# A change to a kernel

A Trainium2 kernel in raw Bass. Each change is traced through the code before it is run; then its result is given, and at the end why.

## The inputs

From the reference program:

~~~python
kernel_name = 'mk_seq_preln_d1_jaxref_r4_cf9b87'
~~~

The reference program's inputs, by name, type and shape:

~~~text
L0_attn_input_tensor: float32 [4, 1024, 256]
L0_attn_ln_gamma: float32 [256]
L0_attn_ln_beta: float32 [256]
L0_attn_W_in: float32 [256, 1160]
L0_attn_b_in: float32 [1160]
L0_attn_A_log: float32 [8]
L0_attn_D_skip: float32 [8]
L0_attn_dt_bias: float32 [8]
L0_attn_W_out: float32 [512, 256]
L0_attn_b_out: float32 [256]
L0_ffn_Wr: float32 [8, 256]
L0_ffn_br: float32 [8]
L0_ffn_Wl1: float32 [8, 256, 1024]
L0_ffn_bl1: float32 [8, 1024]
L0_ffn_Wl2: float32 [8, 512, 256]
L0_ffn_bl2: float32 [8, 256]
L0_ffn_biases_N: float32 [8]
~~~

## The kernel

This version passes the check below. Parts that the changes do not touch are left out, as marked.

~~~python
from contextlib import ExitStack
import concourse.bass as bass
from concourse import mybir
ALU = mybir.AluOpType
ACT = mybir.ActivationFunctionType
# ... lines 6 to 11 stand in the diff
P = 128
D = 256
DK = D // P
INNER = 512
FB = INNER // P
HEADS = 8
HD = INNER // HEADS
STATE = 64
PROJ = 2 * INNER + 2 * STATE + HEADS
BATCH, SEQ = 4, 1024
TOKENS = BATCH * SEQ
CHUNKS = TOKENS // P
CPS = SEQ // P
GC = 4
GT_ = GC * P
EPS = 1e-5
NE = 8
HID = 512
TOPK = 2
# ... lines 31 to 36 stand in the diff
GROUP_PRODUCTS = ["u0", "u1", "bd", "cb", "z0", "cum", "z1", "z2", "z3"]
RING = len(GROUP_PRODUCTS)
class Steps:
    def __init__(self, eng, sem, base=0, per_round=0, r=0):
        self.eng, self.sem, self.base, self.per_round, self.r, self.n = eng, sem, base, per_round, r, 0
    def did(self, ins):
        self.n += 1
        ins.then_inc(self.sem, 1)
        return self.n
    def wait(self, n=None):
        n = self.n if n is None else n
        self.eng.wait_ge(self.sem, self.per_round * self.r + (self.base + n) if self.per_round else self.base + n)
    def link(self, ins):
        self.wait(self.did(ins))
def wait_here(eng, scratch):
    eng.tensor_tensor(scratch[:, 0:1], scratch[:, 1:2], scratch[:, 1:2], ALU.add)
def split_matmul(pe, dst, lhs, rhs, start, stop):
# ... lines 54 to 60 stand in the diff
            return c.enter_context(nc.sbuf_tensor(name, shape, dt))
        consts = {
            "ident": sb("ident", [P, P]), "le": sb("le", [P, P]), "gt": sb("gt", [P, P]),
            "lt": sb("lt", [P, P]), "ones": sb("ones", [P, P]), "half": sb("half", [P, 8]),
        }
        scores = sb("scores", [P, CHUNKS, NE])
# ... lines 67 to 83 stand in the diff
        return ctx.enter_context(nc.sbuf_tensor(name, shape, dt))
    def sem(name):
        return ctx.enter_context(nc.semaphore(name))
    def bank(name):
        return ctx.enter_context(nc.psum_tensor(name, [P, 512], F32))
    ident, le, gt, lt, ones, half = (consts[k] for k in ("ident", "le", "gt", "lt", "ones", "half"))
    winp = [sb(f"win_{n}", [P, DK, PROJ], F32R) for n in ("high", "low")]
    wouts = sb("wouts", [P, FB, D])
    win_bd = sb("win_bd", [P, DK, STATE + HEADS])
    gtr = sb("gtr", [P, P], F32R)
# ... lines 94 to 101 left out
    scratch, scratched = sb("scratch", [1, 2]), sem("scratched")
# ... lines 103 to 108 left out
    utp = [sb(f"ut_{n}", [P, 2, DK, GT_], F32R) for n in ("high", "low")]
# ... lines 110 to 115 left out
    aap = [sb(f"aa_{n}", [P, 2, GC, HEADS], F32R) for n in ("high", "low")]
# ... lines 117 to 120 left out
    segr = [sb(f"segr_{n}", [P, HEADS, P], F32R) for n in ("high", "low")]
# ... lines 122 to 128 left out
    px, pg, py, po = bank("px"), bank("pg"), bank("py"), bank("po")
    raw = sil[:].rearrange("p a f t -> p (a f t)")
    win_raw = raw[:, 0:DK * PROJ].rearrange("p (d n) -> p d n", d=DK)
    c_const, c_load, masks = sem("c_const"), sem("c_load"), sem("masks")
    cleared, nega_ready, high_ready, parts_ready, ul_ready = (
        sem(n) for n in ("cleared", "nega_ready", "high_ready", "parts_ready", "ul_ready"))
    x_in, xp_stored, xf_stored = ([sem(f"{n}{k}") for k in range(2)] for n in ("x_in", "xp_stored", "xf_stored"))
    stats1, rstd1, x1_ready, xr_ready, stats2, rstd2, u0_ready = (
        sem(n) for n in ("stats1", "rstd1", "x1_ready", "xr_ready", "stats2", "rstd2", "u0_ready"))
    a_full, a_free, bd_ready, sp_ready, a_ready, sil_ready = (
        sem(n) for n in ("a_full", "a_free", "bd_ready", "sp_ready", "a_ready", "sil_ready"))
    segr_ready, seg_full, l_ready, g_full, gm_ready, m_ready = (
        sem(n) for n in ("segr_ready", "seg_full", "l_ready", "g_full", "gm_ready", "m_ready"))
    x_full, xs_ready, dtx_ready, wx_ready, dxs_ready = (
        sem(n) for n in ("x_full", "xs_ready", "dtx_ready", "wx_ready", "dxs_ready"))
    n_full, st_ready, yi_full, ye_full, y_ready, yt_full, gate_ready, o_full, xp_ready = (
        sem(n) for n in ("n_full", "st_ready", "yi_full", "ye_full", "y_ready", "yt_full", "gate_ready", "o_full",
                         "xp_ready"))
    stats3, rstd3, xf_ready, xft_full, xft_ready, sc_full, sc_ready = (
        sem(n) for n in ("stats3", "rstd3", "xf_ready", "xft_full", "xft_ready", "sc_full", "sc_ready"))
    dve_did, act_did, pool_did = sem("dve_did"), sem("act_did"), sem("pool_did")
# ... lines 150 to 163 left out
    def here(n, end):
# ... lines 165 to 169 left out
    def _(sp):
        def load_x(g_dram, half_):
            sp.dma_start(xi[:, half_], g_dram).then_inc(x_in[half_], 16)
# ... lines 173 to 175 left out
        for dst, src in ((gams[:], gam), (bets[:], bet), (win_raw, win), (bzs[:], bz), (bcbs[:], bcb),
# ... lines 177 to 179 left out
            sp.dma_start(dst, src).then_inc(c_load, 16)
        load_x(xg_dram[1], 1)
        sp.wait_ge(cleared, 1)
        sp.dma_start(zero_rows, wx[:, 0, 0:D]).then_inc(c_const, 16)
        def body(s, last):
            for c in range(CPS + 2):
                if c % GC == 0 and c < CPS and not last:
                    g = c // GC
                    sp.wait_ge(xr_ready, gcnt(s, g))
                    load_x(xg_dram[bass.ds(2 * s + (g + 2), 1)].rearrange("a p c d -> (a p) c d"), g)
                if 1 <= c <= CPS:
                    n = c - 1
                    sp.wait_ge(xp_ready, cnt(s, n))
                    sp.dma_start(out[bass.ds(s * SEQ + n * P, P), :], xp[:, par(n)]) \
                        .then_inc(xp_stored[par(n)], 16)
                    sp.wait_ge(xf_ready, cnt(s, n))
                    sp.dma_start(xf_dram[bass.ds(s * SEQ + n * P, P), :], xf[:, par(n)]) \
                        .then_inc(xf_stored[par(n)], 16)
# ... lines 198 to 200 left out
        for k in range(2):
            sp.wait_ge(xp_stored[k], 16 * (CHUNKS // 2 + 1))
            sp.wait_ge(xf_stored[k], 16 * (CHUNKS // 2 + 1))
        sp.wait_ge(c_const, 16)
    @block.gpsimd
    def _(pool):
        steps0 = Steps(pool, masks)
        pool.memset(wx[:, 0, 0:D], 0.0).then_inc(cleared, 1)
# ... lines 209 to 211 left out
        for t, op, base, mult, step, fill in ((ident, ALU.not_equal, 0, 1, -1, 1.0), (le, ALU.is_ge, 0, -1, 1, 0.0),
                                              (gt, ALU.is_gt, 0, 1, -1, 0.0), (lt, ALU.is_gt, 0, -1, 1, 0.0)):
# ... lines 214 to 216 left out
        def rstd(dst, src, n, ready, value, done):
            pool.wait_ge(ready, value)
            pool.tensor_tensor(dst, src, half[:, 0:n], ALU.pow).then_inc(done, 1)
        def residual(s, g, steps, a, b):
# ... lines 221 to 223 left out
            ins = pool.tensor_tensor(xr[:, h, a:b], xr[:, h, a:b],
                                     bouts[:].unsqueeze(1).to_broadcast([P, b - a, D]), ALU.add)
            if b == GC:
                ins.then_inc(xr_ready, 1)
        def segment(s, n):
# ... lines 229 to 232 left out
            for part in range(2):
                ins = pool.tensor_tensor(segr[part][:], le[:].unsqueeze(1).to_broadcast([P, HEADS, P]),
                                         aap[part][:, h, k].bitcast(F32).unsqueeze(2).to_broadcast([P, HEADS, P]),
                                         ALU.mult)
            ins.then_inc(segr_ready, 1)
# ... lines 238 to 290 left out
    def _(act):
# ... lines 292 to 299 left out
        act.activation(nega[:], alogs[:], ACT.Exp).then_inc(nega_ready, 1)
        act.wait_ge(act_did, 1)
        act.activation(winp[0][:], win_raw, ACT.Identity).then_inc(high_ready, 1)
        act.wait_ge(masks, 10)
        act.activation(gtr[:], gt[:], ACT.Identity).then_inc(high_ready, 1)
        def group(s, g, parts):
            h = g % 2
            for k, what in enumerate(GROUP_PRODUCTS):
# ... lines 308 to 310 left out
                if what != "bd":
                    act.wait_ge(a_full, gcnt(s, g - 1, RING) + (k + 1))
                if what in ("u0", "u1"):
                    d = int(what[1])
                    act.activation(ut[:, d], src[:], ACT.Identity, bias=bets[:, d:d + 1],
                                   scale=gams[:, d:d + 1])
                    act.activation(utp[0][:, h, d], src[:], ACT.Identity, bias=bets[:, d:d + 1],
                                   scale=gams[:, d:d + 1]).then_inc(a_free, 1)
                elif what == "bd":
# ... lines 320 to 323 left out
                    act.activation(spe[:], spa[:], ACT.Exp, scale=-1.0).then_inc(act_did, 1)
# ... lines 325 to 333 left out
                else:
                    f = int(what[1])
                    act.wait_ge(sil_ready, gcnt(s, g - 1, FB) + (f + 1))
# ... lines 337 to 354 left out
        def step(s, c, end):
            k, g = c % GC, c // GC + 1
            def place(name):
                if group_here(g, end):
                    group(s, g, [what for what in PLACES[k].get(name, ()) if what != "bd"])
# ... lines 360 to 379 left out
    def _(dve):
# ... lines 381 to 385 left out
        def stats(src, ve, mv, steps, done):
# ... lines 387 to 392 left out
            dve.tensor_scalar(ve[:], mv[:, :, 1], EPS, None, ALU.add).then_inc(done, 1)
        def normalise(dst, src, mv, rs, done):
            for k in range(GC):
                ins = dve.tensor_scalar(dst[:, k], src[:, k], mv[:, k, 0:1], rs[:, k:k + 1], ALU.subtract, ALU.mult)
            ins.then_inc(done, 1)
# ... lines 398 to 407 left out
        def second_norm(s, g):
            dve.wait_ge(rstd2, gcnt(s, g))
            if not (isinstance(s, int) and 2 * s + g == 0):
                dve.wait_ge(a_full, gcnt(s, g - 2, RING) + 2)
# ... lines 412 to 417 left out
        def steps_dt(s, g, steps):
# ... lines 419 to 424 left out
            dve.tensor_tensor(aap[1][:, h], aa[:, h], aap[0][:, h].bitcast(F32), ALU.subtract).then_inc(a_ready, 1)
        def by_token(s, g):
            n = GC * (STATE + HEADS)
            dve.wait_ge(a_full, gcnt(s, g - 1, RING) + (GROUP_PRODUCTS.index("bd") + 1))
            dve.tensor_tensor(bd[:, g % 2], pa[0][:, 0:n].rearrange("p (c n) -> p c n", c=GC),
                              bdts[:].unsqueeze(1).to_broadcast([P, GC, STATE + HEADS]), ALU.add).then_inc(bd_ready, 1)
# ... lines 431 to 434 left out
        def inner_x(s, n):
            dve.wait_ge(x_full, cnt(s, n))
            dve.tensor_tensor(xs[:, par(n)], px[:], bxs[:], ALU.add).then_inc(xs_ready, 1)
        def masked(s, n):
            dve.wait_ge(g_full, cnt(s, n))
            dve.tensor_tensor(gm[:, par(n)], pg[:, 0:P], le[:], ALU.mult).then_inc(gm_ready, 1)
        def mixing(s, n):
            dve.wait_ge(gm_ready, cnt(s, n))
            dve.wait_ge(l_ready, cnt(s, n))
            dve.tensor_tensor(lm[:, par(n)], lm[:, par(n)],
                              gm[:, par(n)].unsqueeze(1).to_broadcast([P, HEADS, P]), ALU.mult).then_inc(m_ready, 1)
        def state(s, n, steps):
# ... lines 447 to 456 left out
            dve.tensor_tensor(new, new, pg[0:STATE, :], ALU.add).then_inc(st_ready, 1)
        def gate(s, n):
            h, k = gpar(n)
            dve.wait_ge(yt_full, cnt(s, n))
            dve.wait_ge(sil_ready, gcnt(s, n // GC, FB) + 2)
            dve.tensor_tensor(gT[:, par(n)].rearrange("p (f t) -> p f t", f=FB),
                              py[:].rearrange("p (f t) -> p f t", f=FB), sil[:, h, :, k * P:(k + 1) * P], ALU.mult) \
                .then_inc(gate_ready, 1)
        def residual(s, n, steps):
# ... lines 466 to 468 left out
            dve.tensor_tensor(xp[:, par(n)], po[:, 0:D], xr[:, h, k], ALU.add).then_inc(xp_ready, 1)
# ... lines 470 to 474 left out
            dve.tensor_scalar(ve3[:], mv3[:, 1:2], EPS, None, ALU.add).then_inc(stats3, 1)
# ... lines 476 to 480 left out
        def output(s, n, steps):
# ... lines 482 to 485 left out
            if n % CPS:
# ... lines 487 to 491 left out
                dve.tensor_tensor(yy, yy, ya[:], ALU.add).then_inc(y_ready, 1)
            else:
                dve.tensor_tensor(yy, py[:], dxs[:, par(n)], ALU.add).then_inc(y_ready, 1)
        steps = Steps(dve, dve_did)
        dve.wait_ge(high_ready, 1)
        dve.tensor_tensor(winp[1][:], win_raw, winp[0][:].bitcast(F32), ALU.subtract).then_inc(parts_ready, 1)
# ... lines 498 to 561 left out
    def _(pe):
# ... lines 563 to 565 left out
        def group(s, g, parts):
            h = g % 2
            for k, what in enumerate(GROUP_PRODUCTS):
                if what not in parts:
                    continue
                dst = pa[k % 2]
                pe.wait_ge(a_free, gcnt(s, g - 1, RING) + max(k + 1, 2))
                if what in ("u0", "u1"):
                    d = int(what[1])
                    pe.wait_ge(u0_ready, gcnt(s, g))
                    for c in range(GC):
                        ins = pe.transpose(dst[:, c * P:(c + 1) * P], u0[:, c, d * P:(d + 1) * P], ident[:])
                elif what == "bd":
                    pe.wait_ge(a_free, gcnt(s, g - 1, RING) + 4)
                    n0 = STATE + HEADS
                    for c in range(GC):
                        for d in range(DK):
                            ins = pe.matmul(dst[:, c * n0:(c + 1) * n0], ut[:, d, c * P:(c + 1) * P], win_bd[:, d],
                                            start=d == 0, stop=d == DK - 1)
                elif what == "cb":
                    pe.wait_ge(ul_ready, gcnt(s, g, 2))
                    for d in range(DK):
                        ins = split_matmul(pe, dst[:], [w[:, d, 2 * INNER:2 * INNER + 2 * STATE] for w in winp],
                                           [u[:, h, d] for u in utp], d == 0, d == DK - 1)
                elif what == "cum":
                    pe.wait_ge(a_ready, gcnt(s, g))
                    n = GC * HEADS
                    for j, m in enumerate((le, gt, ones)):
                        ins = pe.matmul(dst[:, j * n:(j + 1) * n], m[:], aa[:, h].rearrange("p c n -> p (c n)"),
                                        start=True, stop=True)
                else:
                    f = int(what[1])
                    for d in range(DK):
                        ins = split_matmul(pe, dst[:], [w[:, d, f * P:(f + 1) * P] for w in winp],
                                           [u[:, h, d] for u in utp], d == 0, d == DK - 1)
                ins.then_inc(a_full, 1)
        def inner_x(s, n):
# ... lines 603 to 605 left out
            for d in range(DK):
                ins = split_matmul(pe, px[:], [u[:, h, d, k * P:(k + 1) * P] for u in utp],
                                   [w[:, d, INNER:2 * INNER] for w in winp], d == 0, d == DK - 1)
            ins.then_inc(x_full, 1)
        def segment_sums(s, n):
# ... lines 611 to 615 left out
            for j in range(2):
                for part in (1, 0):
                    ins = pe.matmul(ps[j][:], gtr[:], segr[part][:, 4 * j:4 * j + 4].rearrange("p h i -> p (h i)"),
                                    start=part == 1, stop=part == 0)
            ins.then_inc(seg_full, 1)
# ... lines 621 to 634 left out
        def transposed(s, n):
            pe.wait_ge(y_ready, cnt(s, n))
            for f in range(FB):
                ins = pe.transpose(py[:, f * P:(f + 1) * P], y[:, par(n), f * P:(f + 1) * P], ident[:])
            ins.then_inc(yt_full, 1)
        def out_proj(s, n):
# ... lines 641 to 643 left out
            for f in range(FB):
                ins = pe.matmul(po[:, 0:D], gT[:, par(n), f * P:(f + 1) * P], wouts[:, f], start=f == 0,
                                stop=f == FB - 1)
            ins.then_inc(o_full, 1)
        def within(s, n):
# ... lines 649 to 652 left out
            for hh in range(HEADS):
                ins = pe.matmul(py[:, hh * HD:(hh + 1) * HD], lm[:, par(n), hh], dtx[:, par(n), hh * HD:(hh + 1) * HD],
                                start=True, stop=True)
            ins.then_inc(yi_full, 1)
# ... lines 657 to 662 left out
        def turn_xf(s, n, exps):
# ... lines 664 to 666 left out
            for d in range(DK):
                ins = pe.transpose(ps[0][:, d * P:(d + 1) * P], xf[:, par(n), d * P:(d + 1) * P], ident[:])
            ins.then_inc(xft_full, 1)
        def router(s, n):
            pe.wait_ge(xft_ready, s * CPS + (n + 2))
            for d in range(DK):
                ins = pe.matmul(ps[1][:, 0:NE], xft[:, par(n), d], wrs[:, d], start=d == 0, stop=d == DK - 1)
            ins.then_inc(sc_full, 1)
# ... lines 675 to 679 left out
        def step(s, c, end):
            k, g = c % GC, c // GC + 1
            def place(name):
                if group_here(g, end):
                    group(s, g, PLACES[k].get(name, ()))
            if here(c, end) and c % CPS != CPS - 1:
                new_state(s, c)
            if here(c + 1, end):
                inner_x(s, c + 1)
            place("first")
            if here(c + 1, end):
# ... lines 691 to 699 stand in the diff
                turn_xf(s, c - 2, c + 1 if here(c + 1, end) else CPS - 1)
            place("b")
            if here(c - 2, end):
                router(s, c - 2)
            if here(c + 1, end):
                within(s, c + 1)
                if (c + 1) % CPS:
                    across(s, c + 1)
            place("c")
        for c in FIRST:
            step(0, c, False)
        with pe.Fori(0, BATCH - 1) as s:
            for c in ROUND:
                step(s, c, False)
        for c in ROUND:
# ... lines 715 to 727 stand in the diff
    top, wts, biased, cand = sb("top", [P, CHUNKS]), sb("wts", te), sb("biased", te), sb("cand", te)
    pick = sb("pick", [P, TOPK, CHUNKS, NE])
    order = sb("order", [P, NE])
    val = sb("val", [P, TOPK, CHUNKS])
# ... lines 732 to 773 stand in the diff
                                        (iota_r[:], [[1, P]], 0, 0), (iota_t[:], [[1, TILES]], 0, 0),
                                        (token1[:], [[0, TOPK], [P, CHUNKS]], 1, 1), (spare[:], [[0, 1]], TOKENS + 1, 1)):
            pool.iota(t, pattern=pattern, base=start, channel_multiplier=mult,
# ... lines 777 to 791 stand in the diff
        do = steps.link
        def per_chunk(t):
            return t.unsqueeze(2).to_broadcast(te)
        def per_expert(t):
            return t[:].unsqueeze(1).to_broadcast(te)
        dve.wait_ge(b_in, 16)
        do(dve.tensor_copy(eb3[:, 0], ebs[:]))
        do(dve.tensor_tensor(eb_rest[:], ebs[:], eb3[:, 0], ALU.subtract))
        do(dve.tensor_copy(eb3[:, 1], eb_rest[:]))
        do(dve.tensor_tensor(eb_rest[:], eb_rest[:], eb3[:, 1], ALU.subtract))
        dve.tensor_copy(eb3[:, 2], eb_rest[:]).then_inc(b_out, 1)
        dve.wait_ge(rows_in, 32)
        do(dve.tensor_tensor(scores[:], scores[:], per_expert(brs), ALU.add))
        do(dve.tensor_reduce(top[:], scores[:], AX_X, ALU.max))
        dve.tensor_tensor(wts[:], scores[:], per_chunk(top[:]), ALU.subtract).then_inc(e_in, 1)
        do(dve.tensor_tensor(biased[:], scores[:], per_expert(bns), ALU.add))
        dve.wait_ge(iotas, 7)
# ... lines 809 to 816 left out
        dve.tensor_tensor(chosen[:], pick[:, 0], pick[:, 1], ALU.add).then_inc(chosen_ready, 1)
        dve.wait_ge(e_out, 1)
# ... lines 819 to 824 left out
        do(dve.tensor_tensor(total[:], val[:, 0], val[:, 1], ALU.add))
        do(dve.reciprocal(total[:], total[:]))
        do(dve.tensor_tensor(val[:], val[:], total[:].unsqueeze(1).to_broadcast([P, TOPK, CHUNKS]), ALU.mult))
        dve.wait_ge(counted, 1)
        do(dve.tensor_copy(before[0][:], pt[:, 0:CHUNKS * NE].rearrange("p (c e) -> p c e", e=NE)))
        src, far = 0, 1
        while far < CHUNKS:
            a, b = before[src], before[1 - src]
            steps.did(dve.tensor_copy(b[:, 0:far], a[:, 0:far]))
# ... lines 834 to 842 stand in the diff
            a, b = upto[s2], upto[1 - s2]
            steps.did(dve.tensor_copy(b[:, 0:far], a[:, 0:far]))
            do(dve.tensor_tensor(b[:, far:], a[:, far:], a[:, 0:NE - far], ALU.add))
            s2, far = 1 - s2, 2 * far
        last_tile = upto[s2]
        do(dve.tensor_tensor(base[:], last_tile[:], tiles[:], ALU.subtract))
        do(dve.tensor_tensor(slot[:], upto_chunk[:], pt[:, 0:CHUNKS * NE].rearrange("p (c e) -> p c e", e=NE),
                             ALU.subtract))
        do(dve.tensor_tensor(slot[:], slot[:], pr[:, 0:CHUNKS * NE].rearrange("p (c e) -> p c e", e=NE), ALU.add))
        do(dve.scalar_tensor_tensor(slot[:], per_expert(base), float(P), slot[:], ALU.mult, ALU.add))
        for k in range(TOPK):
            do(dve.tensor_tensor(cand[:], slot[:], pick[:, k], ALU.mult))
            do(dve.tensor_reduce(slots[:, k], cand[:], AX_X, ALU.add))
        flat = slots[:].rearrange("p k c -> p (k c)")
        do(dve.tensor_copy(slot_i[:], flat))
        do(dve.tensor_scalar(tile_i[:], slot_i[:], P.bit_length() - 1, None, ALU.arith_shift_right))
# ... lines 859 to 874 stand in the diff
        do(dve.tensor_scalar(tab["expert"][:, 0:TILES], ex_f[:], float(NE - 1), None, ALU.min))
        dve.wait_ge(tabled, CHOICES)
        do(dve.tensor_copy(named[:], pr[:, 0:2 * TILES].rearrange("p (j t) -> p j t", j=2)))
        do(dve.tensor_copy(tab["weight"][:], named[:, 1]))
        do(dve.tensor_scalar(tab["gather"][:, 0:TILES], named[:, 0], 1.0, 0.0, ALU.subtract, ALU.max))
        do(dve.tensor_scalar(empty[:], named[:, 0], 0.0, spare[:], ALU.is_equal, ALU.mult))
        do(dve.scalar_tensor_tensor(dest[:], named[:, 0], 1.0, empty[:], ALU.subtract, ALU.add))
        do(dve.tensor_copy(tab["scatter"][:], dest[:]))
    @block.tensor
    def _(pe):
        flat = chosen[:].rearrange("p c e -> p (c e)")
# ... lines 886 to 898 stand in the diff
        return ctx.enter_context(nc.semaphore(name))
    def bank(name):
        return ctx.enter_context(nc.psum_tensor(name, [P, 512], F32))
    ident = consts["ident"]
    ones3 = sb("ones3", [3, P], BF16)
    scratch, scratched = sb("scratch_pool", [1, 2]), sem("scratched_pool")
# ... lines 905 to 921 stand in the diff
    ROUNDS = TILES // UNROLL
    @block.gpsimd
    def _(pool):
        pool.memset(scratch[:], 0.0).then_inc(scratched, 1)
        pool.wait_ge(scratched, 1)
        def gather(i, j):
            k = j % UNROLL
            pool.tensor_copy(ig[:, k:k + 1], tab["gather"][:, bass.ds(UNROLL * i + j, 1)]).then_inc(ig_ready, 1)
            pool.wait_ge(ig_ready, UNROLL * i + (j + 1))
            wait_here(pool, scratch)
            pool.indirect_dma_start(xg[:, k], None, xf_dram, bass.IndirectOffsetOnAxis(ap=ig[:, k:k + 1], axis=0)) \
                .then_inc(gathered[k], 16)
        for j in range(AHEAD):
            gather(0, j)
        def body(i, last):
            for j in range(UNROLL):
                if not last or j + AHEAD < UNROLL:
                    pool.wait_ge(xt_full, UNROLL * i + (j + 1))
                    gather(i, j + AHEAD)
                pool.tensor_copy(isc[:, j % 2:j % 2 + 1], tab["scatter"][:, bass.ds(UNROLL * i + j, 1)]) \
                    .then_inc(is_ready, 1)
                pool.wait_ge(is_ready, UNROLL * i + (j + 1))
                pool.wait_ge(yw_ready, UNROLL * i + (j + 1))
                if not (isinstance(i, int) and i == 0 and j == 0):
                    pool.wait_ge(added, 16 * UNROLL * i + 16 * j)
                wait_here(pool, scratch)
                pool.indirect_dma_start(out, bass.IndirectOffsetOnAxis(ap=isc[:, j % 2:j % 2 + 1], axis=0),
                                        yw[:, j % 2], None, compute_op=ALU.add).then_inc(added, 16)
        body(0, False)
        with pool.Fori(1, ROUNDS - 1) as i:
            body(i, False)
        body(ROUNDS - 1, True)
        pool.wait_ge(added, 16 * TILES)
# ... lines 955 to 969 stand in the diff
        def body(i, last):
            for j in range(UNROLL):
                if not last or j + 2 < UNROLL:
                    xt_copy(i, j + 2)
                if not last or j + 1 < UNROLL:
                    tanh(i, j + 1)
                ht_copy(i, j)
        with act.Fori(0, ROUNDS - 1) as i:
            body(i, False)
        body(ROUNDS - 1, True)
# ... lines 980 to 989 stand in the diff
        def weigh(i, j):
            b = j % 2
            dve.tensor_copy(wt[:, b:b + 1], tab["weight"][:, bass.ds(UNROLL * i + j, 1)]).then_inc(wt_ready, 1)
            dve.wait_ge(wt_ready, UNROLL * i + (j + 1))
            dve.wait_ge(y_full, UNROLL * i + (j + 1))
# ... lines 995 to 1005 stand in the diff
            body(i, False)
        body(ROUNDS - 1, True)
    @block.tensor
    def _(pe):
        pe.sem_inc(xt_full, 1)
        pe.wait_ge(ones_ready, 1)
        def transpose_x(i, j, guard=True):
# ... lines 1013 to 1019 stand in the diff
        def expert(i, j):
            return pe.value_load(tab["expert"][0:1, bass.ds(UNROLL * i + j, 1)], min_val=0, max_val=NE - 1)
        def up(i, j, half, guard=True):
            b = j % 2
# ... lines 1024 to 1042 stand in the diff
        def down(i, j):
            b = j % 2
            e = expert(i, j)
# ... lines 1046 to 1055 stand in the diff
        up(0, 0, 1, guard=False)
        transpose_x(0, 1)
        def body(i, last):
            for j in range(UNROLL):
                if not last or j + 2 < UNROLL:
                    transpose_x(i, j + 2)
                more, guard = not last or j + 1 < UNROLL, not (isinstance(i, int) and i == 0 and j == 0)
                if more:
                    up(i, j + 1, 0, guard)
                transpose_h(i, j)
                if more:
                    up(i, j + 1, 1, guard)
                down(i, j)
# ... lines 1069 to 1072 left out
def kernel(**inputs):
# ... lines 1074 to 1076 left out
    def arr(name):
        return np.asarray(inputs["L0_" + name])
    def blocks(w):
        return w.reshape(-1, P, w.shape[-1]).transpose(1, 0, 2)
    b_in, w_in = arr("attn_b_in"), arr("attn_W_in")
    n_b = 2 * INNER
    w_in = np.concatenate([w_in[:, :n_b], w_in[:, n_b + STATE:n_b + 2 * STATE], w_in[:, n_b:n_b + STATE],
                           w_in[:, n_b + 2 * STATE:]], axis=1)
    laid = {
        "x": arr("attn_input_tensor").reshape(TOKENS, D),
        "win": blocks(w_in), "wout": blocks(arr("attn_W_out")),
        "gam": arr("attn_ln_gamma").reshape(DK, P).T, "bet": arr("attn_ln_beta").reshape(DK, P).T,
        "bz": b_in[:INNER].reshape(FB, P).T,
        "bcb": np.concatenate([b_in[n_b + STATE:n_b + 2 * STATE], b_in[n_b:n_b + STATE]]).reshape(2 * STATE, 1),
        "bx": b_in[INNER:n_b].reshape(1, INNER),
        "bdt": np.concatenate([b_in[n_b:n_b + STATE], b_in[PROJ - HEADS:]]).reshape(1, -1),
# ... lines 1093 to 1100 stand in the diff
    nc = bacc.Bacc("TRN2", target_bir_lowering=False, num_devices=1)
    aps = {k: nc.dram_tensor("in_" + k, v.shape, mybir.dt.from_np(v.dtype), kind="ExternalInput").ap()
           for k, v in laid.items()}
    out = nc.dram_tensor("out_rows", (TOKENS + P, D), F32, kind="ExternalOutput").ap()
    build(nc, out=out, **aps)
    r = run_bass_kernel_spmd(nc, [{"in_" + k: v for k, v in laid.items()}], core_ids=[0])
    return r.results[0]["out_rows"][:TOKENS].reshape(BATCH, SEQ, D)
~~~

## The check

Each version is built for the chip and then run in the instruction-level simulator with its race detector on. The run must end, and the outputs must be finite and agree with the reference within bounds. A version can fail by a data race, a semaphore race, a deadlock, NaN or inf, wrong values, a read of memory that it has not written, or a refusal by the build. The simulator fills memory that was never written with NaN and refuses most reads of bytes that still belong to an earlier tile.

## Change 1, to the kernel above

~~~diff
--- before.py
+++ after.py
@@ -6,6 +6,7 @@
 F32 = mybir.dt.float32
 F32R = mybir.dt.float32r
 BF16 = mybir.dt.bfloat16
+F16 = mybir.dt.float16
 I32 = mybir.dt.int32
 U32 = mybir.dt.uint32
 AX_X = mybir.AxisListType.X
@@ -31,6 +32,12 @@
 CHOICES = TOPK * CHUNKS
 TILES = (TOPK * TOKENS + NE * (P - 1)) // P + 1
 EB = 2 * HID + D
+EW1 = DK * 2 * HID
+EW = EW1 + FB * D
+PIECE = EW // 2
+PIECES = NE * EW // PIECE
+RAWS = 3
+LOW = 64.0
 UNROLL = 4
 AHEAD = 3
 TPAD = TILES + AHEAD + 1
@@ -54,7 +61,7 @@
     pe.matmul(dst, lhs[1], rhs[0], start=start, stop=False)
     pe.matmul(dst, lhs[0], rhs[1], start=False, stop=False)
     return pe.matmul(dst, lhs[0], rhs[0], start=False, stop=stop)
-def build(nc, x, win, wout, gam, bet, bz, bcb, bx, bdt, alog, dskip, dtb, bout, wr, br, bn, w1, w2, eb, out):
+def build(nc, x, win, wout, gam, bet, bz, bcb, bx, bdt, alog, dskip, dtb, bout, wr, br, bn, we, eb, out):
     xf_dram = nc.dram_tensor("xf_dram", (TOKENS, D), F32, kind="Internal").ap()
     with ExitStack() as ctx:
         def sb(name, shape, dt=F32, c=ctx):
@@ -67,17 +74,16 @@
         with ExitStack() as c:
             mamba(nc, c, consts, scores, xf_dram, x, win, wout, gam, bet, bz, bcb, bx, bdt, alog, dskip, dtb,
                   bout, wr, out)
-        w1s = sb("w1s", [P, NE, DK, 2 * HID])
-        w2s = sb("w2s", [P, NE, FB, D])
+        wh, wl = sb("wh", [P, NE * EW], F32R), sb("wl", [P, NE * EW], F16)
         b3 = sb("b3", [3, NE * EB], BF16)
         tab = {
             "gather": sb("gather", [P, TPAD], U32), "scatter": sb("scatter", [P, TILES], U32),
             "weight": sb("weight", [P, TILES]), "expert": sb("expert", [1, TPAD], I32),
         }
         with ExitStack() as c:
-            route(nc, c, consts, scores, tab, w1s, w2s, b3, w1, w2, eb, br, bn)
+            route(nc, c, consts, scores, tab, wh, wl, b3, we, eb, br, bn)
         with ExitStack() as c:
-            experts(nc, c, consts, tab, w1s, w2s, b3, xf_dram, out)
+            experts(nc, c, consts, tab, wh, wl, b3, xf_dram, out)
 def mamba(nc, ctx, consts, scores, xf_dram, x, win, wout, gam, bet, bz, bcb, bx, bdt, alog, dskip, dtb, bout,
           wr, out):
     def sb(name, shape, dt=F32):
@@ -691,9 +697,9 @@
                 segment_sums(s, c + 1)
             if here(c, end):
                 transposed(s, c)
-            place("a")
             if here(c + 1, end):
                 scores_cb(s, c + 1)
+            place("a")
             if here(c - 1, end):
                 out_proj(s, c - 1)
             if here(c - 2, end):
@@ -715,13 +721,14 @@
             step(BATCH - 1, c, True)
 PLACES = [{}, {"first": ["u0", "u1"], "a": ["bd"]}, {"a": ["cb"], "b": ["z0"], "c": ["cum"]},
           {"a": ["z1"], "b": ["z2"], "c": ["z3"]}]
-def route(nc, ctx, consts, scores, tab, w1s, w2s, b3, w1, w2, eb, br, bn):
+def route(nc, ctx, consts, scores, tab, wh, wl, b3, we, eb, br, bn):
     def sb(name, shape, dt=F32):
         return ctx.enter_context(nc.sbuf_tensor(name, shape, dt))
     def sem(name):
         return ctx.enter_context(nc.semaphore(name))
     lt, ones = consts["lt"], consts["ones"]
     te = [P, CHUNKS, NE]
+    raw = sb("raw", [P, RAWS, PIECE])
     brs, bns = sb("brs", [P, NE]), sb("bns", [P, NE])
     ebs, eb_rest, eb3 = sb("ebs", [P, NE * EB // P]), sb("eb_rest", [P, NE * EB // P]), \
         sb("eb3", [P, 3, NE * EB // P], BF16)
@@ -732,42 +739,45 @@
     total = sb("total", [P, CHUNKS])
     chosen = sb("chosen", te)
     before = [sb("before0", te), sb("before1", te)]
-    many, iota_k = sb("many", [P, NE, CHUNKS]), sb("iota_k", [P, CHUNKS])
+    many, iota_k = cand[:].rearrange("p c e -> p (c e)").rearrange("p (e c) -> p e c", e=NE), \
+        sb("iota_k", [P, CHUNKS])
     tiles = sb("tiles", [P, NE])
     upto = [sb("upto0", [P, NE]), sb("upto1", [P, NE])]
     base = sb("base", [P, NE])
-    slot, slots = sb("slot", te), sb("slots", [P, TOPK, CHUNKS])
+    slot, slots = biased, sb("slots", [P, TOPK, CHUNKS])
     slot_i, tile_i, row_i = (sb(n, [P, CHOICES], I32) for n in ("slot_i", "tile_i", "row_i"))
     tile_f, row_f = sb("tile_f", [P, CHOICES]), sb("row_f", [P, CHOICES])
     iota_r, iota_t = sb("iota_r", [P, P]), sb("iota_t", [P, TILES])
     token1 = sb("token1", [P, TOPK, CHUNKS])
     spare = sb("spare", [P, 1])
-    hot_t = sb("hot_t", [P, CHOICES, 2, TILES])
     RINGS = 4
+    hot_t = sb("hot_t", [P, RINGS, 2, TILES])
     hot_r = sb("hot_r", [P, RINGS, P])
     named = sb("named", [P, 2, TILES])
     empty, dest = sb("empty", [P, TILES]), sb("dest", [P, TILES])
     ex_t, ex_f = sb("ex_t", [1, TILES, NE]), sb("ex_f", [1, TILES])
     pr = ctx.enter_context(nc.psum_tensor("pr", [P, 512], F32))
     pt = ctx.enter_context(nc.psum_tensor("pt", [P, 512], F32))
-    rows_in, loaded, w_in, b_in, b_out, iotas, e_in, e_out, chosen_ready, counted = (
-        sem(n) for n in ("rows_in", "r_loaded", "w_in", "b_in", "b_out", "iotas", "e_in", "e_out", "chosen_ready", "counted"))
-    onehot, tabled, did, w_ready, id_ready, tf_ready = (
-        sem(n) for n in ("onehot", "tabled", "route_did", "w_ready", "id_ready", "tf_ready"))
+    w_in = [sem(f"w_in{k}") for k in range(RAWS)]
+    wh_ready, rest_ready, wl_ready = sem("wh_ready"), sem("rest_ready"), sem("wl_ready")
+    rows_in, loaded, b_in, b_out, iotas, e_in, e_out, chosen_ready, counted = (
+        sem(n) for n in ("rows_in", "r_loaded", "b_in", "b_out", "iotas", "e_in", "e_out", "chosen_ready", "counted"))
+    onehot, tabled, did = sem("onehot"), sem("tabled"), sem("route_did")
     block = ctx.enter_context(nc.Block())
     @block.sync
     def _(sp):
         sp.dma_start(brs[:], br[0].partition_broadcast(P)).then_inc(rows_in, 16)
         sp.dma_start(bns[:], bn[0].partition_broadcast(P)).then_inc(rows_in, 16)
         sp.dma_start(ebs[:], eb).then_inc(b_in, 16)
-        for e in range(NE):
-            sp.dma_start(w1s[:, e], w1[:, e]).then_inc(w_in, 16)
-            sp.dma_start(w2s[:, e], w2[:, e]).then_inc(w_in, 16)
-        sp.wait_ge(b_out, 1)
-        for k in range(3):
-            sp.dma_start(b3[k:k + 1, :], eb3[:, k]).then_inc(loaded, 16)
+        for n in range(PIECES):
+            if n >= RAWS:
+                sp.wait_ge(wl_ready, n - RAWS + 1)
+            sp.dma_start(raw[:, n % RAWS], we[:, n * PIECE:(n + 1) * PIECE]).then_inc(w_in[n % RAWS], 16)
+            if n == RAWS:
+                sp.wait_ge(b_out, 1)
+                for k in range(3):
+                    sp.dma_start(b3[k:k + 1, :], eb3[:, k]).then_inc(loaded, 16)
         sp.wait_ge(loaded, 16 * 3)
-        sp.wait_ge(w_in, 16 * 2 * NE)
     @block.gpsimd
     def _(pool):
         for t, pattern, start, mult in ((order[:], [[-1, NE]], NE, 0), (iota_k[:], [[P, CHUNKS]], 0, 0),
@@ -777,15 +787,29 @@
                       allow_small_or_imprecise_dtypes=True).then_inc(iotas, 1)
         pool.memset(tab["gather"][:, TILES:], 0)
         pool.memset(tab["expert"][:, TILES:], 0).then_inc(iotas, 1)
-        pool.wait_ge(iotas, 7)
-        pool.wait_ge(tf_ready, 1)
-        pool.tensor_tensor(hot_t[:, :, 0], hot_t[:, :, 0],
-                           token1[:].rearrange("p k c -> p (k c)").unsqueeze(2).to_broadcast([P, CHOICES, TILES]),
-                           ALU.mult).then_inc(id_ready, 1)
+        for n in range(PIECES):
+            pool.wait_ge(wh_ready, n + 1)
+            piece = raw[:, n % RAWS]
+            pool.tensor_tensor(piece, piece, wh[:, n * PIECE:(n + 1) * PIECE].bitcast(F32), ALU.subtract) \
+                .then_inc(rest_ready, 1)
     @block.scalar
     def _(act):
-        act.wait_ge(e_in, 1)
-        act.activation(wts[:], wts[:], ACT.Exp).then_inc(e_out, 1)
+        def high(n):
+            act.wait_ge(w_in[n % RAWS], 16 * (n // RAWS + 1))
+            act.activation(wh[:, n * PIECE:(n + 1) * PIECE], raw[:, n % RAWS], ACT.Identity).then_inc(wh_ready, 1)
+        def low(n):
+            act.wait_ge(rest_ready, n + 1)
+            act.activation(wl[:, n * PIECE:(n + 1) * PIECE], raw[:, n % RAWS], ACT.Identity, scale=LOW) \
+                .then_inc(wl_ready, 1)
+        for n in range(PIECES):
+            high(n)
+            if n == 1:
+                act.wait_ge(e_in, 1)
+                act.activation(wts[:], wts[:], ACT.Exp).then_inc(e_out, 1)
+            if n >= 2:
+                low(n - 2)
+        for n in (PIECES - 2, PIECES - 1):
+            low(n)
     @block.vector
     def _(dve):
         steps = Steps(dve, did)
@@ -834,9 +858,9 @@
             do(dve.tensor_tensor(b[:, far:], a[:, far:], a[:, 0:CHUNKS - far], ALU.add))
             src, far = 1 - src, 2 * far
         upto_chunk = before[src]
-        do(dve.tensor_tensor(many[:], upto_chunk[:, CHUNKS - 1].unsqueeze(2).to_broadcast([P, NE, CHUNKS]),
+        do(dve.tensor_tensor(many, upto_chunk[:, CHUNKS - 1].unsqueeze(2).to_broadcast([P, NE, CHUNKS]),
                              iota_k[:].unsqueeze(1).to_broadcast([P, NE, CHUNKS]), ALU.is_gt))
-        do(dve.tensor_reduce(tiles[:], many[:], AX_X, ALU.add))
+        do(dve.tensor_reduce(tiles[:], many, AX_X, ALU.add))
         do(dve.tensor_copy(upto[0][:], tiles[:]))
         s2, far = 0, 1
         while far < NE:
@@ -859,16 +883,15 @@
         do(dve.tensor_scalar(row_i[:], slot_i[:], P - 1, None, ALU.bitwise_and))
         do(dve.tensor_copy(tile_f[:], tile_i[:]))
         do(dve.tensor_copy(row_f[:], row_i[:]))
-        do(dve.tensor_tensor(hot_t[:, :, 0], iota_t[:].unsqueeze(1).to_broadcast([P, CHOICES, TILES]),
-                             tile_f[:].unsqueeze(2).to_broadcast([P, CHOICES, TILES]), ALU.is_equal))
-        dve.tensor_tensor(hot_t[:, :, 1], hot_t[:, :, 0],
-                          val[:].rearrange("p k c -> p (k c)").unsqueeze(2).to_broadcast([P, CHOICES, TILES]),
-                          ALU.mult).then_inc(tf_ready, 1)
+        number, weight = token1[:].rearrange("p k c -> p (k c)"), val[:].rearrange("p k c -> p (k c)")
         for a in range(CHOICES):
             if a >= RINGS:
                 dve.wait_ge(tabled, a - RINGS + 1)
-            dve.tensor_scalar(hot_r[:, a % RINGS], iota_r[:], row_f[:, a:a + 1], None, ALU.is_equal) \
-                .then_inc(onehot, 1)
+            dve.tensor_scalar(hot_r[:, a % RINGS], iota_r[:], row_f[:, a:a + 1], None, ALU.is_equal)
+            for j, value in enumerate((number, weight)):
+                ins = dve.tensor_scalar(hot_t[:, a % RINGS, j], iota_t[:], tile_f[:, a:a + 1], value[:, a:a + 1],
+                                        ALU.is_equal, ALU.mult)
+            ins.then_inc(onehot, 1)
         do(dve.tensor_tensor(ex_t[:], last_tile[0:1].unsqueeze(1).to_broadcast([1, TILES, NE]),
                              iota_t[0:1].unsqueeze(2).to_broadcast([1, TILES, NE]), ALU.is_le))
         do(dve.tensor_reduce(ex_f[:], ex_t[:], AX_X, ALU.add))
@@ -886,13 +909,11 @@
         pe.wait_ge(chosen_ready, 1)
         pe.matmul(pr[:, 0:CHUNKS * NE], lt[:], flat, start=True, stop=True)
         pe.matmul(pt[:, 0:CHUNKS * NE], ones[:], flat, start=True, stop=True).then_inc(counted, 1)
-        pe.wait_ge(tf_ready, 1)
-        pe.wait_ge(id_ready, 1)
         for a in range(CHOICES):
             pe.wait_ge(onehot, a + 1)
-            pe.matmul(pr[:, 0:2 * TILES], hot_r[:, a % RINGS], hot_t[:, a].rearrange("p j t -> p (j t)"),
+            pe.matmul(pr[:, 0:2 * TILES], hot_r[:, a % RINGS], hot_t[:, a % RINGS].rearrange("p j t -> p (j t)"),
                       start=a == 0, stop=a == CHOICES - 1).then_inc(tabled, 1)
-def experts(nc, ctx, consts, tab, w1s, w2s, b3, xf_dram, out):
+def experts(nc, ctx, consts, tab, wh, wl, b3, xf_dram, out):
     def sb(name, shape, dt=F32):
         return ctx.enter_context(nc.sbuf_tensor(name, shape, dt))
     def sem(name):
@@ -905,17 +926,17 @@
     ig, isc = sb("ig", [P, UNROLL], U32), sb("isc", [P, 2], U32)
     wt = sb("wt", [P, 2])
     xg = sb("xg", [P, UNROLL, D])
-    xt = sb("xt", [P, 2, DK, P])
+    xth, xtl, xts = sb("xth", [P, 2, D], F32R), sb("xtl", [P, 2, D], F32R), sb("xts", [P, 2, D], F16)
+    hth, htl, hts = sb("hth", [P, 2, HID], F32R), sb("htl", [P, 2, HID], F32R), sb("hts", [P, 2, HID], F16)
     tg, sg, hh = sb("tg", [P, 2, HID]), sb("sg", [P, 2, HID]), sb("hh", [P, 2, HID])
-    ht = sb("ht", [P, 2, FB, P])
     yw = sb("yw", [P, 2, D])
     pa_, pb_ = [bank("pha0"), bank("pha1")], [bank("phb0"), bank("phb1")]
     pxt, pht, pyy = bank("pxt"), bank("pht"), bank("pyy")
-    (start, ig_ready, gathered, xt_full, xt_ready, a_full, h_full, tanh_ready, hh_ready, ht_full, ht_ready, y_full, wt_ready,
-     yw_ready, is_ready, ones_ready, sg_ready) = (
-        sem(n) for n in ("start", "ig_ready", "gathered_", "xt_full", "xt_ready", "e_a_full", "h_full", "tanh_ready", "hh_ready",
-                         "ht_full", "ht_ready", "y_full", "wt_ready", "yw_ready", "is_ready", "ones_ready",
-                         "sg_ready"))
+    (ig_ready, xt_full, xth_ready, xts_ready, xtl_ready, a_full, h_full, tanh_ready, hh_ready, ht_full, hth_ready,
+     hts_ready, htl_ready, y_full, wt_ready, yw_ready, is_ready, ones_ready, sg_ready) = (
+        sem(n) for n in ("ig_ready", "xt_full", "xth_ready", "xts_ready", "xtl_ready", "e_a_full", "h_full",
+                         "tanh_ready", "hh_ready", "ht_full", "hth_ready", "hts_ready", "htl_ready", "y_full",
+                         "wt_ready", "yw_ready", "is_ready", "ones_ready", "sg_ready"))
     gathered = [sem(f"gathered{k}") for k in range(UNROLL)]
     added = sem("added")
     block = ctx.enter_context(nc.Block())
@@ -955,15 +976,17 @@
     @block.scalar
     def _(act):
         def xt_copy(i, j):
+            b = j % 2
             act.wait_ge(xt_full, UNROLL * i + (j + 2))
-            act.activation(xt[:, j % 2].rearrange("p d t -> p (d t)"), pxt[:, 0:D], ACT.Identity) \
-                .then_inc(xt_ready, 1)
+            act.activation(xth[:, b], pxt[:, 0:D], ACT.Identity).then_inc(xth_ready, 1)
+            act.activation(xts[:, b], pxt[:, 0:D], ACT.Identity, scale=1.0 / LOW).then_inc(xts_ready, 1)
         def tanh(i, j):
             act.wait_ge(a_full, UNROLL * i + (j + 1))
             act.activation(tg[:, j % 2], pa_[j % 2][:], ACT.Tanh, scale=0.5).then_inc(tanh_ready, 1)
         def ht_copy(i, j):
             act.wait_ge(ht_full, UNROLL * i + (j + 1))
-            act.activation(ht[:, j % 2].rearrange("p f t -> p (f t)"), pht[:], ACT.Identity).then_inc(ht_ready, 1)
+            act.activation(hth[:, j % 2], pht[:], ACT.Identity).then_inc(hth_ready, 1)
+            act.activation(hts[:, j % 2], pht[:], ACT.Identity, scale=1.0 / LOW).then_inc(hts_ready, 1)
         xt_copy(0, 0)
         xt_copy(0, 1)
         tanh(0, 0)
@@ -980,10 +1003,19 @@
     @block.vector
     def _(dve):
         dve.memset(ones3[:], 1.0).then_inc(ones_ready, 1)
-        def swiglu(i, j):
+        def low_x(i, j):
+            dve.wait_ge(xth_ready, UNROLL * i + (j + 1))
+            dve.tensor_tensor(xtl[:, j % 2], pxt[:, 0:D], xth[:, j % 2].bitcast(F32), ALU.subtract) \
+                .then_inc(xtl_ready, 1)
+        def low_h(i, j):
+            dve.wait_ge(hth_ready, UNROLL * i + (j + 1))
+            dve.tensor_tensor(htl[:, j % 2], pht[:], hth[:, j % 2].bitcast(F32), ALU.subtract).then_inc(htl_ready, 1)
+        def gate(i, j):
             b = j % 2
             dve.wait_ge(tanh_ready, UNROLL * i + (j + 1))
             dve.scalar_tensor_tensor(sg[:, b], tg[:, b], 1.0, pa_[b][:], ALU.add, ALU.mult).then_inc(sg_ready, 1)
+        def hidden(i, j):
+            b = j % 2
             dve.wait_ge(sg_ready, UNROLL * i + (j + 1))
             dve.wait_ge(h_full, UNROLL * i + (j + 1))
             dve.scalar_tensor_tensor(hh[:, b], sg[:, b], 0.5, pb_[b][:], ALU.mult, ALU.mult).then_inc(hh_ready, 1)
@@ -995,11 +1027,20 @@
             if not (isinstance(i, int) and i == 0 and j < 2):
                 dve.wait_ge(added, 16 * UNROLL * i + 16 * (j - 1))
             dve.tensor_scalar(yw[:, b], pyy[:, 0:D], wt[:, b:b + 1], None, ALU.mult).then_inc(yw_ready, 1)
-        swiglu(0, 0)
-        def body(i, last, first=False):
+        low_x(0, 0)
+        low_x(0, 1)
+        gate(0, 0)
+        hidden(0, 0)
+        def body(i, last):
             for j in range(UNROLL):
-                if not last or j + 1 < UNROLL:
-                    swiglu(i, j + 1)
+                more = not last or j + 1 < UNROLL
+                if not last or j + 2 < UNROLL:
+                    low_x(i, j + 2)
+                if more:
+                    gate(i, j + 1)
+                low_h(i, j)
+                if more:
+                    hidden(i, j + 1)
                 weigh(i, j)
         body(0, False)
         with dve.Fori(1, ROUNDS - 1) as i:
@@ -1013,7 +1054,8 @@
             k = j % UNROLL
             pe.wait_ge(gathered[k], 16 * i + 16 * (j // UNROLL + 1))
             if guard:
-                pe.wait_ge(xt_ready, UNROLL * i + j)
+                pe.wait_ge(xts_ready, UNROLL * i + j)
+                pe.wait_ge(xtl_ready, UNROLL * i + j)
             for d in range(DK):
                 ins = pe.transpose(pxt[:, d * P:(d + 1) * P], xg[:, k, d * P:(d + 1) * P], ident[:])
             ins.then_inc(xt_full, 1)
@@ -1024,19 +1066,22 @@
             e = expert(i, j)
             if guard:
                 pe.wait_ge(hh_ready, UNROLL * i + (j - 1))
-            pe.wait_ge(xt_ready, UNROLL * i + (j + 1))
+            pe.wait_ge(xts_ready, UNROLL * i + (j + 1))
+            pe.wait_ge(xtl_ready, UNROLL * i + (j + 1))
             dst = (pa_[b], pb_[b])[half]
             pe.matmul(dst[:], ones3[:], b3[:, bass.ds(e * EB + half * HID, HID)], start=True, stop=False)
             for d in range(DK):
-                ins = pe.matmul(dst[:], xt[:, b, d],
-                                w1s[:, bass.ds(e, 1), d, half * HID:(half + 1) * HID]
-                                .rearrange("p a n -> p (a n)"), start=False, stop=d == DK - 1)
+                here, at = slice(d * P, (d + 1) * P), bass.ds(e * EW + (d * 2 * HID + half * HID), HID)
+                pe.matmul(dst[:], xts[:, b, here], wl[:, at], start=False, stop=False)
+                pe.matmul(dst[:], xtl[:, b, here], wh[:, at], start=False, stop=False)
+                ins = pe.matmul(dst[:], xth[:, b, here], wh[:, at], start=False, stop=d == DK - 1)
             ins.then_inc((a_full, h_full)[half], 1)
         def transpose_h(i, j):
             b = j % 2
             pe.wait_ge(hh_ready, UNROLL * i + (j + 1))
             if not (isinstance(i, int) and i == 0 and j == 0):
-                pe.wait_ge(ht_ready, UNROLL * i + j)
+                pe.wait_ge(hts_ready, UNROLL * i + j)
+                pe.wait_ge(htl_ready, UNROLL * i + j)
             for f in range(FB):
                 ins = pe.transpose(pht[:, f * P:(f + 1) * P], hh[:, b, f * P:(f + 1) * P], ident[:])
             ins.then_inc(ht_full, 1)
@@ -1046,10 +1091,13 @@
             if not (isinstance(i, int) and i == 0 and j == 0):
                 pe.wait_ge(yw_ready, UNROLL * i + j)
             pe.matmul(pyy[:, 0:D], ones3[:], b3[:, bass.ds(e * EB + 2 * HID, D)], start=True, stop=False)
-            pe.wait_ge(ht_ready, UNROLL * i + (j + 1))
+            pe.wait_ge(hts_ready, UNROLL * i + (j + 1))
+            pe.wait_ge(htl_ready, UNROLL * i + (j + 1))
             for f in range(FB):
-                ins = pe.matmul(pyy[:, 0:D], ht[:, b, f], w2s[:, bass.ds(e, 1), f].rearrange("p a n -> p (a n)"),
-                                start=False, stop=f == FB - 1)
+                here, at = slice(f * P, (f + 1) * P), bass.ds(e * EW + (EW1 + f * D), D)
+                pe.matmul(pyy[:, 0:D], hts[:, b, here], wl[:, at], start=False, stop=False)
+                pe.matmul(pyy[:, 0:D], htl[:, b, here], wh[:, at], start=False, stop=False)
+                ins = pe.matmul(pyy[:, 0:D], hth[:, b, here], wh[:, at], start=False, stop=f == FB - 1)
             ins.then_inc(y_full, 1)
         transpose_x(0, 0, guard=False)
         up(0, 0, 0, guard=False)
@@ -1093,8 +1141,9 @@
         "alog": arr("attn_A_log").reshape(1, HEADS), "dskip": arr("attn_D_skip").reshape(1, HEADS),
         "dtb": arr("attn_dt_bias").reshape(1, HEADS), "bout": arr("attn_b_out").reshape(1, D),
         "wr": blocks(arr("ffn_Wr").T), "br": arr("ffn_br").reshape(1, NE), "bn": arr("ffn_biases_N").reshape(1, NE),
-        "w1": arr("ffn_Wl1").reshape(NE, DK, P, 2 * HID).transpose(2, 0, 1, 3),
-        "w2": arr("ffn_Wl2").reshape(NE, FB, P, D).transpose(2, 0, 1, 3),
+        "we": np.concatenate([arr("ffn_Wl1").reshape(NE, DK, P, 2 * HID).transpose(2, 0, 1, 3).reshape(P, NE, EW1),
+                              arr("ffn_Wl2").reshape(NE, FB, P, D).transpose(2, 0, 1, 3).reshape(P, NE, FB * D)],
+                             axis=2).reshape(P, NE * EW),
         "eb": np.concatenate([arr("ffn_bl1"), arr("ffn_bl2")], axis=1).reshape(P, NE * EB // P),
     }
     laid = {k: np.ascontiguousarray(v) for k, v in laid.items()}
~~~

### Trace

1. Hunks in order.
   - `F16` and the constants `EW1`, `EW`, `PIECE`, `PIECES`, `RAWS`, `LOW` are added.
   - `build`: `w1s`/`w2s` become `wh` (F32R) and `wl` (F16).
   - Mamba PE step: `place("a")` moves behind `scores_cb`.
   - `route`: adds `raw`. `many` becomes a view of `cand`, `slot` becomes `biased`, and `hot_t` shrinks to a ring of 4. Semaphores `w_in[3]`, `wh_ready`, `rest_ready`, `wl_ready` are new; `id_ready` and `tf_ready` go.
   - SP, Pool and ACT of `route`: a piecewise split of the weights. DVE and PE: one-hot rings.
   - `experts`: `xt`/`ht` become high, low and scaled parts with their own semaphores. DVE gains `low_x`/`low_h`, and PE runs three matmuls per block.
   - Host: one array `we`.

2. Constants. `EW1` = 2·2·512 = 2048 and `EW` = 2048 + 4·256 = 3072. `PIECE` = 1536 and `PIECES` = 8·3072/1536 = 16. `TILES` = (8192+1016)//128+1 = 72, so there are 18 rounds of 4.

3. Does `route` still fit?
   - Held outside it: `wh` 98304, `wl` 49152, `b3` 20480, `tab` 1184, consts 2592, scores 1024, together 172736 bytes.
   - Route: `raw` 18432; `brs`/`bns` 64; `ebs`, `eb_rest`, `eb3` 1120; `top` 128; `wts`, `biased`, `cand` 3072; `pick` 2048; `order` 32; `val` 256; `total` 128; `chosen` 1024; `before` 2048; `iota_k` 128; `tiles`, `upto`, `base` 128; `slots` 256; three integer arrays 768; `tile_f`, `row_f` 512; iotas 800; `token1`, `spare` 260; `hot_t` 2304; `hot_r` 2048; `named` 576; `empty`, `dest` 576; `ex_t` 2304; `ex_f` 288. The sum is 39300.
   - Total 212036. The Trainium skill's SBUF page gives 224 KiB less a 16 KiB descriptor scratch, about 208 KiB, so about 800 bytes remain. Padding of small arrays adds at most tens of bytes each. It fits narrowly.
   - Experts adds about 34088, for 206824. That fits, and seven PSUM banks are unchanged.

4. Weight pipeline. Can the raw ring lose data or deadlock?
   - SP loads pieces 0 to 2 freely. Piece 3 waits `wl_ready` ≥ 1, which is `low(0)`, the last reader of slot 0. Piece 15 waits 13, which is `low(12)`, also slot 0.
   - ACT runs high(0), high(1), Exp, high(2), low(0), high(3), low(1). Exp waits `e_in`, for which DVE needs `b_in` and `rows_in`, both sent by SP beforehand. `b_out` precedes `e_in` on DVE, so SP's wait at n = 3 also clears.
   - high(3) needs piece 3, which needs only low(0), already issued. The last trips high(15), low(13), low(14), low(15) close the ring.
   - Each `w_in[k]` has one DMA in flight, because the slot's next load comes after ACT waited on the former one. Counts 16·(n//3+1) are full.
   - Pool rewrites `piece` after `wh_ready` n+1, when high(n) has read it, and ACT reads it after `rest_ready` n+1. All three operands are SBUF. No cycle and no unordered pair.

5. Do the aliases clash? `many` is 8×32 = 256 elements over `cand`. It is written and reduced under `do` before the `cand` writes in the slot loop. `slot` is first written after the choices are formed, and Exp touches only `wts`. Lines 809–816 and 819–824 are left out, but every later printed reader of `slot` expects the new value. `biased` has no printed later use.

6. One-hot ring. At a = 4 DVE waits `tabled` ≥ 1, the matmul of a = 0; at a = 63 it waits 60. The third instruction carries `onehot`, and the VectorE queue is FIFO. Both pointer scalars are fp32 `[P,1]`. `token1` comes from Pool, but DVE has already executed `dve.wait_ge(iotas, 7)`: six iotas plus the memset. Every wait on `tf_ready` and `id_ready` goes with its producers.

7. Experts, start. PE issues transpose(0), then up(0), needing `xts_ready` 1 and `xtl_ready` 1. DVE's `low_x(0,0)` needs `xth_ready` 1, given by ACT after `xt_full` 2. Then transpose(1), `low_x(0,1)`, tanh(0), gate(0) and hidden(0) follow. Nothing sticks.

8. Middle trip j.
   - PE: transpose_x(j+2), up(j+1,0), transpose_h(j), up(j+1,1), down(j).
   - ACT: xt_copy(j+2), tanh(j+1), ht_copy(j).
   - DVE: low_x(j+2), gate(j+1), low_h(j), hidden(j+1), weigh(j).
   - hidden(j+1) needs up(j+1,1), which follows transpose_h(j); transpose_h(j) needs hidden(j), hts(j-1) and htl(j-1), all from the previous trip. down(j) needs htl(j), issued earlier on DVE. There is no cycle. The last trip drops the matching calls on all three engines.

9. Slot reuse. xth/xtl/xts slot b is rewritten for j+2 only after `xt_full` of j+2, which PE completes after up(j). hth/htl/hts likewise follow down(j). `pxt` and `pht` are overwritten only after both the scaled and the low counts, and `xts_ready` implies the earlier `xth` on the FIFO ACT. `pa_`/`pb_` in up(j+1,0) wait for hidden(j-1), which stands behind gate(j-1). Every hazard that involves a write closes.

10. Do ACT and DVE meet in one PSUM bank? `xts` reads `pxt` right behind `xth`, while DVE's `low_x` reads `pxt` after `xth_ready` alone. The same holds for `pht` with `hts` and `low_h`. The Trainium skill's PSUM page counts simultaneous reads from two engines in one bank and quadrant as a collision. On silicon this pair is unordered and likely overlaps. It is read against read; both readers see stable data, so a detector of conflicting writes would not report it. This stays open.

11. Values and operands. Weight index max is 7·3072 + 3072 = 24576, in range; the host layout matches d·1024+half·512 and `EW1`+f·256. xts·wl carries 1/64 times 64, which cancels. Types pair F16/F16 and F32R/F32R, accumulating in fp32. Only the low·low term is dropped.

12. Mamba move. `cb` for the next group is issued at k = 2, and chunk c+1 of that group first needs it at k = 3, so `scores_cb` never precedes its inputs. Whether DVE waits for `bd` before freeing `pg` rests on left-out lines; no printed line shows a cycle.

13. Weighing. Space, rings, counts and types close. The riskiest new access is DVE's `low_x` read of `pxt` beside ACT's `xts` read. Its overwriting is closed by `pe.wait_ge(xtl_ready, UNROLL * i + j)`, but the shared-bank reads are not ordered, so a bank conflict is the leading alternative. Next come the unseen DVE order and the margin of about 800 bytes. A pass is forecast with moderate confidence.

Verdict before the run: it passes the check (chance of passing: 64 in 100).

### Result

The version failed with a data race.

~~~text
PsumBankConflict: PSUM bank conflict (core 0): DVE READ(pxt) and the earlier Activation READ(pxt) both use PSUM bank 4, partitions 0-31, and nothing orders them: the earlier instruction is Activation instruction #319 and engine DVE is only synchronized with Activation instructions through #318.
Prior Instruction I-4055 : ACT Activation out=[dt.float16@xts_set:[[512, 128], [1, 256]]] in=[dt.float32@pxt_set:[[512, 128], [1, 256]], 0, 0.015625, 0] func=ActivationFunctionType.Identity  update:S[xts_ready]++1
Current Instruction I-4144 : DVE TensorTensor wait:S[xth_ready]>=1 out=[dt.float32r@xtl_set:[[512, 128], [1, 256]]] in=[dt.float32@pxt_set:[[512, 128], [1, 256]], dt.float32@xth_set:[[512, 128], [1, 256]]] op=AluOpType.subtract  update:S[xtl_ready]++1
~~~

## Trying a fix

Step 10 names this pair. Activation #319 (I-4055) is the scaled read of `pxt` into `xts`; the DVE read I-4144 in `low_x` waits only for `xth_ready` ≥ 1, thus through #318. `low_h` has the same slip on `pht`. Waits on `xts_ready` and `hts_ready` cover both reads.

~~~diff
--- before.py
+++ after.py
@@ -1005,9 +1005,9 @@
         dve.memset(ones3[:], 1.0).then_inc(ones_ready, 1)
         def low_x(i, j):
-            dve.wait_ge(xth_ready, UNROLL * i + (j + 1))
+            dve.wait_ge(xts_ready, UNROLL * i + (j + 1))
             dve.tensor_tensor(xtl[:, j % 2], pxt[:, 0:D], xth[:, j % 2].bitcast(F32), ALU.subtract) \
                 .then_inc(xtl_ready, 1)
         def low_h(i, j):
-            dve.wait_ge(hth_ready, UNROLL * i + (j + 1))
+            dve.wait_ge(hts_ready, UNROLL * i + (j + 1))
             dve.tensor_tensor(htl[:, j % 2], pht[:], hth[:, j % 2].bitcast(F32), ALU.subtract).then_inc(htl_ready, 1)
         def gate(i, j):
~~~

Each scaled copy stands behind its high copy on the in-order ACT queue, so the new count covers both reads of the bank and the write of `xth` or `hth`. The counts are equal, and neither scaled copy waits for DVE's low part of the same tile, so no cycle appears. The two high semaphores stay unwaited, which is harmless. A later fault in the unrun expert rounds or in the values remains the main risk. Chance of passing: 88 in 100.

The patched version passed the check.

The pass confirms that `low_x` and `low_h` behind the scaled copies satisfy the check; the patched version was not run on a chip. It cures the fault, and the only overlap it gives up is the one that the bank forbids. The failing run stopped at `pxt`, so the `pht` edit was not proven alone. `xth_ready` and `hth_ready` are now counted but never waited on; no other place needs the repair.

## Why change 1 failed

The deciding rule is in the Trainium skill's PSUM page: any two different engines among TensorE, ScalarE and VectorE collide in one bank and quadrant, reads against reads included. Before the change only ACT read `pxt` and `pht` after the transposes, so no second reader existed. On a chip, overlapping reads raise `PSUM_COLLISION` and mostly return wrong data, as that page measured for ScalarE with VectorE.

On a chip. This kernel: not run.

The trace in hindsight. Step 10 found the exact pair, cited the collision rule and judged that on silicon it is "unordered and likely overlaps". It then discounted the pair with "both readers see stable data, so a detector of conflicting writes would not report it" and left it open. That limit on the detector was assumed: the check names a data race without limiting it to writes, and the PSUM rule includes two reads. Nor do both readers see stable data on a chip: in a collision they mostly get wrong values. The wait in the first `low_x(0, 0)` already settled the case before the run.

Step 13 carried this over, calling the conflict only "the leading alternative" to a pass. Step 9's "Every hazard that involves a write closes" stands, but it covers only half the PSUM rule. The byte totals in step 3, the ring counts in step 4 and the `iotas` count in step 6 recount correctly. The patched version left all of them as they were and passed.

To carry over. When a change adds a second engine that reads a PSUM bank, check that a wait, on either side, orders each of its reads against every read by the other engine in the same quadrants, not only against the one whose result it needs. Two reads of one bank and quadrant by two different engines, with nothing that orders them, already conflict.
